# A change to a kernel

A Trainium2 kernel in Tile. Each change is traced through the code before it is run; then its result is given, and at the end why.

## The kernel

This version passes the check below. Parts that the changes do not touch are left out, as marked.

~~~python
from contextlib import ExitStack
import concourse.bass as bass
import concourse.tile as tile
from concourse import mybir
from concourse.bass import ds
from concourse.masks import make_identity
from concourse._compat import with_exitstack
F32 = mybir.dt.float32
BF16 = mybir.dt.bfloat16
I32 = mybir.dt.int32
AF = mybir.ActivationFunctionType
OP = mybir.AluOpType
AX = mybir.AxisListType
DVE = mybir.EngineType.DVE
PSUM = bass.MemoryType.PSUM
DRAM = bass.MemoryType.DRAM
P = 128
# ... lines 18 to 22 left out
CC = P * TC
NL = CC // P
WC = 144
WS = 32
CAP = 32
GS = 5
J = 6
SLACK = 64
NOWHERE = 99.0
@with_exitstack
def gnn_kernel(ctx, tc, x, src, dst, ea, ew, W1, b1, W2, b2, fcw, fcrw, attn, loopw, out):
    nc = tc.nc
    N, D = x.shape
    E = src.shape[0]
    assert D == P
    NB = -(-N // P)
    NP = max(N + WC, NB * P)
# ... lines 40 to 45 left out
    CF, crem = divmod(E, CC)
    assert crem % TC == 0 and 0 < crem
    NC = CF + 1
    assert 9 <= NC <= 64
    batches, c0 = [], 0
# ... lines 51 to 54 left out
    NT = len(batches)
    GP = N // P // 4
    BP = 4 * GP
    HB = BP // 2
    G = GP + GS
    F = 5
    NF = G * F + GS
    firsts = [min(max(c * CC * N // E, 0), N - 1) for c in range(NC)]
    lows = [max(f - SLACK, 0) for f in firsts]
    highs = [min(f + SLACK, N - 1) for f in firsts]
    NK = max(min(h + WC - 1, N - 1) // P - l // P + 1 for l, h in zip(lows, highs))
    NK = min(NK, NB)
    blos = [min(l // P, NB - NK) for l in lows]
    const = ctx.enter_context(tc.tile_pool(name="const", bufs=1))
    dram = ctx.enter_context(tc.tile_pool(name="dram", bufs=1, space=DRAM))
    keep = ctx.enter_context(tc.tile_pool(name="keep", bufs=1))
    g1 = dram.tile([N, D], F32, name="g1")
    g2 = dram.tile([N, D], F32, name="g2")
    x1d = dram.tile([N, D], F32, name="x1d")
    zd = dram.tile([N, D], F32, name="zd")
    asd_d = dram.tile([NB * P, 2], F32, name="asd_d")
    md = dram.tile([NB * P, 1], F32, name="md")
    masks = dram.tile([NC, P, GP * P], BF16, name="masks")
# ... lines 78 to 108 left out
    before = const.tile([P, P], F32, name="before")
    behind = const.tile([P, P], F32, name="behind")
    for to in (before, behind):
# ... lines 112 to 137 left out
    swt = keep.tile([P, NC, G], F32, name="swt")
# ... lines 139 to 150 left out
    same = keep.tile([P, NT, P + 1], BF16, name="same")
    last = keep.tile([P, NT, P], BF16, name="last")
# ... lines 153 to 157 left out
    def load_rows(eng, to, of):
        cut = CF // 16 * 16
        body = of[0 : CF * CC].rearrange("(s c) -> s c", c=CC)
        if cut:
            eng.dma_start(to[0:cut, :], body[0:cut, :])
        if cut < CF:
            eng.dma_start(to[cut:CF, :], body[cut:CF, :])
        eng.dma_start(to[CF:NC, 0:crem], of[None, CF * CC : E])
        eng.dma_start(to[CF:NC, crem:CC, None], of[None, E - 1 : E, None].to_broadcast([1, CC - crem, 1]))
    def store_blocks(eng, table, of, b0, n):
        b1_ = min(b0 + n, NB)
        full = min(b1_, NB - 1)
        if full > b0:
            eng.dma_start(table[b0 * P : full * P, :].rearrange("(b p) f -> p b f", p=P), of[:, : full - b0, :])
        if b1_ == NB:
            eng.dma_start(table[(NB - 1) * P : N, :], of[:tail, NB - 1 - b0, :])
    def load_blocks(to, of):
        full = (NB - 1) * P
        nc.scalar.dma_start(to[:, : NB - 1, :], of[0:full, :].rearrange("(b p) f -> p b f", p=P))
        nc.scalar.dma_start(to[:tail, NB - 1, :], of[full:N, :])
    def by_partition(pool, put, cut):
        for t0 in range(0, TC, 8):
# ... lines 180 to 182 left out
            put(slice(t0, t0 + 8), ps[:, :, :NC].rearrange("p t c -> p c t"))
# ... lines 184 to 189 left out
    def cbase_of(c):
        return nc.values_load(cbase_r[0:1, c : c + 1], engines=[DVE], min_val=lows[c], max_val=highs[c],
                              skip_runtime_bounds_check_because=safe)
    def load_some(eng, to, of, b0, n):
        full = min(b0 + n, NB - 1)
        if full > b0:
            eng.dma_start(to[:, : full - b0, :], of[b0 * P : full * P, :].rearrange("(b p) f -> p b f", p=P))
        if b0 + n >= NB:
            eng.dma_start(to[:tail, NB - 1 - b0, :], of[(NB - 1) * P : N, :])
    def transpose_blocks(pool, to, of, first=0, count=NB):
        for b0 in range(first, min(first + count, NB), 4):
# ... lines 201 to 204 left out
            n = sum(nb for _, nb in some)
            nc.scalar.copy(to[:, b0 * P : b0 * P + n], ps[:, :n])
    def invert(deg, pool, ps_pool):
# ... lines 208 to 210 left out
        nc.vector.tensor_scalar(dinv, pos, -1.0, 1.0, op0=OP.mult, op1=OP.add)
# ... lines 212 to 217 left out
        nc.vector.tensor_scalar(fix, fix, -0.5, 1.5, op0=OP.mult, op1=OP.add)
        nc.vector.tensor_mul(dinv, dinv, fix)
        nc.vector.tensor_mul(dinv, dinv, pos)
        ps = ps_pool.tile([NB, P], F32, name="mm")
# ... lines 222 to 225 left out
    def by_dinv(acc, b0, n, pool):
        w = min(n * P, N - b0 * P)
# ... lines 228 to 232 left out
    def scaled(acc, pool):
        rows = [by_dinv(acc, b0, 4, pool) for b0 in range(0, NB, 4)]
        for r in rows:
            next(r)
            next(r, None)
    def split_parts(to, of, pool, eng=nc.gpsimd):
        left = pool.tile([P, 4, D], F32, name="low", bufs=2)[:, : to.shape[1]]
# ... lines 240 to 243 left out
    def table_of(inT, w, table, hot, acc, pool, wp, beside=None):
        nc.vector.memset(acc[:, N:], 0.0)
        for b0 in range(0, NB, 4):
            some = blocks[b0 : b0 + 4]
            ps = pool.tile([P, 4, D], F32, name="mm")
            st = wp.tile([P, 4, D], F32, name="rows", bufs=2)
# ... lines 250 to 253 left out
            if hot is not None and b0 < BP:
                split_parts(hot[:, b0 : b0 + 4], st, wp)
# ... lines 256 to 258 left out
            n = sum(nb for _, nb in some)
            nc.scalar.copy(acc[:, b0 * P : b0 * P + n], ps[:, :n])
            if beside:
                beside()
# ... lines 263 to 281 left out
    def whole(some, b0):
        n = sum(nb == P for _, nb in some)
        return [(P, slice(0, n))] * (n > 0) + [(some[-1][1], slice(n, n + 1))] * (n < len(some))
    def x1_of(acc, b0, n, xp, pool, to_hot):
        some = blocks[b0 : b0 + n]
        w = sum(nb for _, nb in some)
        at = slice(b0 * P, b0 * P + w)
        xt = xp.tile([P, 4, D], F32, name="xt")
        load_some(nc.sync, xt, x, b0, n)
        scale = by_dinv(acc, b0, n, xp)
        next(scale)
        yield
        next(scale, None)
        nc.scalar.activation(acc[:, at], acc[:, at], AF.Sigmoid, bias=cols[:, 1:2])
        yield
        ps = pool.tile([P, 4, D], F32, name="mm")
# ... lines 298 to 302 left out
        yield from normed(xt, some, b0, xp)
        store_blocks(nc.sync, x1d, xt, b0, n)
        yield
        x1T = xp.tile([P, 512], F32, name="x1T")
        ps = pool.tile([P, 512], F32, name="mm")
# ... lines 308 to 311 left out
        st = xp.tile([P, 4, D], F32, name="zrows")
# ... lines 313 to 322 left out
        store_blocks(nc.sync, zd, st, b0, n)
        yield
        ps = pool.tile([P, 512], F32, name="mm")
        nc.tensor.matmul(ps[:, :w], wfl, x1T[:, :w], start=True, stop=True)
        nc.scalar.copy(acc[:, at], ps[:, :w])
        if to_hot and b0 < BP:
            m = min(n, BP - b0)
            part = xp.tile([P, 4, 3, D], BF16, name="part", bufs=1)
            nc.scalar.copy(part[:, :m, 0, :], st[:, :m])
            yield
            left = xp.tile([P, 4, D], F32, name="low")[:, :m]
            nc.vector.tensor_sub(left, st[:, :m], part[:, :m, 0, :])
            nc.vector.tensor_copy(part[:, :m, 1, :], left)
            nc.vector.tensor_sub(part[:, :m, 2, :], left, part[:, :m, 1, :])
            nc.sync.dma_start(hz[:, b0 : b0 + m], part[:, :m])
    def out_of(sum_x, sum_r, b0, n, xp, pool, tag):
        some = blocks[b0 : b0 + n]
        fin = xp.tile([P, 4, D], F32, name="fin", bufs=1)
        load_some(nc.sync, fin, x1d, b0, n)
        yield
        agg = pool.tile([P, 4, D], F32, name="agg", tag=tag)
        for b, nb in some:
# ... lines 345 to 367 stand in the diff
                steps -= 1
    def node_masks(c, wp):
        wm = wp.tile([P, G, WC], F32, name="wm")
        nc.vector.tensor_tensor(wm, iota[:, None, :WC].to_broadcast([P, G, WC]),
                                sdst[:, c, :, None].to_broadcast([P, G, WC]), op=OP.is_equal)
        return wm
    def pick(c, mask, hot, table, ps_g, wp, gots=4, fars=12, between=None):
        rows = []
        if between:
            wm = node_masks(c, wp)
        for g0 in range(0, GP, 4):
            n = min(4, GP - g0)
            ps = ps_g.tile([P, 4, D], F32, name="g")
            for g in range(n):
                for k in range(3):
                    for q in range(4):
                        nc.tensor.matmul(ps[32 * q : 32 * q + 32, g, :],
                                         mask[:, (g0 + g) * P + 32 * q : (g0 + g) * P + 32 * q + 32],
                                         hot[:, 4 * (g0 + g) + q, k, :], start=k == 0, stop=k == 2)
            got = wp.tile([P, 4, D], F32, name="got", bufs=gots)
            for g in range(n):
                nc.scalar.activation(got[:, g, :], ps[:, g, :], AF.Copy, scale=swt[:, c, g0 + g : g0 + g + 1])
            rows += [got[:, g, :] for g in range(n)]
            if between:
                between(g0 // 4)
        for g in range(GS):
            got = wp.tile([P, D], F32, name="far", bufs=fars)
            nc.gpsimd.indirect_dma_start(
                out=got, out_offset=None, in_=table[:, :],
                in_offset=bass.IndirectOffsetOnAxis(ap=sidx[:, c, g : g + 1], axis=0))
            rows.append(got)
        if not between:
            wm = node_masks(c, wp)
        return c, rows, wm
    def weigh(held):
        c, rows, wm = held
        for g in range(GP, G):
            nc.scalar.activation(wm[:, g, :], wm[:, g, :], AF.Copy, scale=swt[:, c, g : g + 1])
    PARTS = -(-GP // 4)
    def scattering(held, ps_w, count=PARTS):
        c, rows, wm = held
        ps = ps_w.tile([P, WC], F32, name="win")
        for g in range(G):
            nc.tensor.matmul(ps, rows[g], wm[:, g, :], start=g == 0, stop=g == G - 1)
            if (g + 1) * count // G > g * count // G:
                yield ps
    def scatter(held, ps_w):
        return next(scattering(held, ps_w, 1))
    def add_in(acc, c, ps):
        at = cbase_of(c)
        nc.vector.tensor_add(acc[:, ds(at, WC)], acc[:, ds(at, WC)], ps)
    rightA = ctx.enter_context(ExitStack())
    accp1 = rightA.enter_context(tc.tile_pool(name="accp1", bufs=1, side="right"))
    edges = ctx.enter_context(ExitStack())
    ed = edges.enter_context(tc.tile_pool(name="ed", bufs=1, side="right"))
# ... lines 423 to 426 left out
    rec = ed.tile([P, NC, TC, F], BF16, name="rec")
    v3 = ed.tile([P, NC, J, 3], BF16, name="v3")
    bpj = ed.tile([P, NC], F32, name="bpj")
    with tc.tile_pool(name="prep", bufs=1) as prep, tc.tile_pool(name="ps_p", bufs=3, space=PSUM) as ps_mm, \
            tc.tile_pool(name="ps_s", bufs=2, space=PSUM) as ps_sm:
        dst_i = prep.tile([NC, CC], I32, name="dst_i")
        src_i = prep.tile([NC, CC], I32, name="src_i")
        ew_f = prep.tile([NC, CC], F32, name="ew_f")
# ... lines 435 to 440 left out
        for to, of in ((w1, W1), (w2, W2), (wf, fcw), (wfr, fcrw), (wl, loopw)):
# ... lines 442 to 445 left out
        dst_f = prep.tile([NC, CC], F32, name="dst_f")
        nc.vector.tensor_copy(dst_f, dst_i)
        src_f = prep.tile([NC, CC], F32, name="src_f")
        nc.gpsimd.tensor_copy(src_f, src_i)
        nc.vector.tensor_tensor(dst_i[:, : CC - 1], dst_f[:, : CC - 1], dst_f[:, 1:], op=OP.is_gt)
        nc.vector.tensor_reduce(odd[:NC, 0:1], dst_i[:, : CC - 1], AX.X, OP.max)
        ends = prep.tile([NC, 2], F32, name="ends")
        nc.vector.tensor_reduce(ends[:, 0:1], dst_f, AX.X, OP.min)
        nc.vector.tensor_reduce(ends[:, 1:2], dst_f, AX.X, OP.max)
# ... lines 455 to 463 left out
        for c in range(NC):
            nc.gpsimd.memset(lim[:, 0, c : c + 1], float(lows[c]))
# ... lines 466 to 474 left out
        nc.vector.tensor_reduce(odd[0:1, 1:2], bad.rearrange("o k c -> o (k c)"), AX.X, OP.max)
# ... lines 476 to 488 left out
        nc.vector.tensor_scalar(pw, pad, -1.0, 1.0, op0=OP.mult, op1=OP.add)
# ... lines 490 to 494 left out
        nc.vector.tensor_reduce(odd[:, 5:6], dl.rearrange("p c t -> p (c t)"), AX.X, OP.max)
        nc.vector.tensor_scalar(odd[:, 5:6], odd[:, 5:6], float(J), None, op0=OP.is_ge)
        nc.vector.tensor_copy(dlb, dl)
        nc.vector.tensor_scalar_add(bpj, relc[:, :, 0], float(J))
        v = prep.tile([P, NC, J], F32, name="v")
        eq = prep.tile([P, NC, TC], F32, name="eq")
        for j in range(J):
            nc.vector.scalar_tensor_tensor(eq, dl, float(j), wts, op0=OP.is_equal, op1=OP.mult)
            nc.vector.tensor_reduce(v[:, :, j], eq, AX.X, OP.add)
# ... lines 504 to 508 left out
        nc.vector.tensor_copy(rec[:, :, :, 0], k_i)
        nc.gpsimd.tensor_copy(rec[:, :, :, 1], relc)
# ... lines 511 to 517 left out
        for to in (blk, grp):
            nc.vector.tensor_scalar(to[:, NC - 1, :], to[:, NC - 1, :], p99[:, 0:1], None, op0=OP.add)
        parts(lambda k: rec[:, :, :, 2 + k], wts, nc.gpsimd)
        d_i = prep.tile([P, NC], I32, name="d_i")
        d_f = prep.tile([P, NC], F32, name="d_f")
        nc.vector.tensor_tensor(d_i, relc[:, :, 0], bb[:, 0, :], op=OP.add)
        nc.vector.tensor_scalar(d_i, d_i, 7, None, op0=OP.arith_shift_right)
        nc.vector.tensor_tensor(d_f, d_i, bb[:, 1, :], op=OP.subtract)
        nc.vector.tensor_tensor(oh5, iota[:, None, :NK].to_broadcast([P, NC, NK]),
                                d_f[:, :, None].to_broadcast([P, NC, NK]), op=OP.is_equal)
        ps = ps_mm.tile([P, 4, D], F32, name="mm")
# ... lines 529 to 532 left out
        for k, to in enumerate((wfT[:, :D], wfrT, wfl, ar_row)):
# ... lines 534 to 538 left out
    hot = hotp.enter_context(tc.tile_pool(name="hot", bufs=1)).tile([P, BP, 3, D], BF16, name="hot")
# ... lines 540 to 543 left out
    sp = sorting.enter_context(tc.tile_pool(name="sort", bufs=2))
    ps_r = sorting.enter_context(tc.tile_pool(name="ps_r", bufs=1, space=PSUM))
    ps_c = sorting.enter_context(tc.tile_pool(name="ps_c", bufs=1, space=PSUM))
# ... lines 547 to 549 left out
    def sort():
        for c0 in range(0, NC, BATCH):
            cs = range(c0, min(c0 + BATCH, NC))
            n = len(cs)
            some = slice(c0, c0 + n)
            rank = sp.tile([P, BATCH, TC], F32, name="rank")
            for c in cs:
# ... lines 557 to 566 left out
                for h in range(2):
                    ks = slice(h * HB, h * HB + HB)
                    full = ps[:, h, : HB * TC].rearrange("p (k t) -> p k t", t=TC)
# ... lines 570 to 595 left out
            pre = ps_c.tile([P, 2, BATCH], F32, name="rec")
# ... lines 597 to 613 left out
            slots = sp.tile([P, BATCH, NF], F32, name="slots")
            for c in cs:
                ohm = sp.tile([P, P, TC], BF16, name="ohm")
# ... lines 617 to 620 left out
                put = sp.tile([P, TC, NF], BF16, name="put")
# ... lines 622 to 626 left out
                ps = ps_c.tile([P, NF], F32, name="rec")
                for t in range(TC):
                    nc.tensor.matmul(ps, ohm[:, :, t], put[:, t, :], start=t == 0, stop=t == TC - 1)
                nc.scalar.copy(slots[:, c - c0, :], ps)
                yield
            field = slots[:, :n, : G * F].rearrange("p c (g f) -> p c g f", f=F)
            sr = sp.tile([P, BATCH * GP], BF16, name="sr")
            nc.vector.tensor_copy(sr[:, : n * GP].rearrange("p (c g) -> p c g", g=GP), field[:, :, :GP, 0])
            ps = ps_c.tile([BATCH * GP, P], F32, name="rec")
            nc.tensor.matmul(ps[: n * GP, :], sr[:, : n * GP], identb, start=True, stop=True)
            srT = sp.tile([BATCH * GP, P], BF16, name="srT")
            nc.vector.tensor_copy(srT[: n * GP, :], ps[: n * GP, :])
            nc.sync.dma_start(srd[some, :].rearrange("c (g s) -> (c g) s", s=P), srT[: n * GP, :])
            nc.vector.tensor_copy(sdst[:, some, :], field[:, :, :, 1])
            nc.vector.tensor_add(swt[:, some, :], field[:, :, :, 2], field[:, :, :, 3])
            nc.vector.tensor_add(swt[:, some, :], swt[:, some, :], field[:, :, :, 4])
            nc.vector.scalar_tensor_tensor(sidx[:, some, :], slots[:, :n, G * F :], float(P), field[:, :, GP:, 0],
                                           op0=OP.mult, op1=OP.add)
            yield
    done = [0]
    work = sort()
    def sort_to(steps):
        while done[0] < steps:
            done[0] += 1
            next(work)
# ... lines 652 to 654 left out
    with tc.tile_pool(name="xs0", bufs=1) as xp, tc.tile_pool(name="ps_d", bufs=3, space=PSUM) as ps_mm, \
            tc.tile_pool(name="ps_dw", bufs=2, space=PSUM) as ps_w:
        xT = xp.tile([P, NP], F32, name="xT")
        for b0 in range(0, NB, 8):
            xs0 = xp.tile([P, 8, D], F32, name="xs0", bufs=3)
# ... lines 660 to 663 left out
        for c in range(NC):
            m = xp.tile([P, WJ], BF16, name="dm", bufs=3)
            nc.vector.tensor_scalar(m, iotab, bpj[:, c : c + 1], None, op0=OP.is_equal)
            ps = ps_w.tile([3, WC], F32, name="win")
            for j in range(J):
                nc.tensor.matmul(ps, v3[:, c, j, :], m[:, J - j : J - j + WC], start=j == 0, stop=j == J - 1)
            at = cbase_of(c)
            nc.vector.tensor_add(deg3[:, ds(at, WC)], deg3[:, ds(at, WC)], ps)
            sort_to(steps_to(0) * (c + 1) // NC)
        deg = xp.tile([P, NB], F32, name="deg")
        nc.vector.memset(deg, 1.0)
        ps = ps_w.tile([P, NB], F32, name="win")
# ... lines 676 to 679 left out
        invert(deg, xp, ps_mm)
        table_of(xT, w1, g1, hot, acc1, ps_mm, xp, lambda: sort_to(min(done[0] + 1, steps_to(NC - 1))))
    with tc.tile_pool(name="conv", bufs=2) as wp, tc.tile_pool(name="ps_g", bufs=3, space=PSUM) as ps_g, \
            tc.tile_pool(name="ps_w", bufs=2, space=PSUM) as ps_w:
        rows_in = {}
        def slot_rows(c):
            if c < NC:
                rows_in[c] = wp.tile([P, GP * P], BF16, name="mask", bufs=4)
                nc.sync.dma_start(rows_in[c], srd[c : c + 1, :].to_broadcast([P, GP * P]))
        def slot_masks(c):
            mask = rows_in.pop(c)
            nc.vector.tensor_scalar(mask, mask, iotap, None, op0=OP.is_equal)
            nc.sync.dma_start(masks[c], mask)
            return mask
        start, total = done[0], steps_to(NC - 1)
# ... lines 695 to 697 left out
        mask, held, win = slot_masks(0), None, None
        for c in range(NC):
            to = min(total, start + -(-(total - start) * (c + 1) // max(NC - BATCH, 1)))
            to = max(to, steps_to(min(c + 2, NC - 1)))
            sort_to((done[0] + to + 1) // 2)
            if win is not None:
                add_in(acc1, c - 2, win)
            new = pick(c, mask, hot, g1, ps_g, wp, 6, 12)
            sort_to(to)
            slot_rows(c + 2)
            if c + 1 < NC:
                mask = slot_masks(c + 1)
            if held is not None:
                weigh(held)
                win = scatter(held, ps_w)
            held = new
        add_in(acc1, NC - 2, win)
        weigh(held)
        add_in(acc1, NC - 1, scatter(held, ps_w))
    sorting.close()
    edges.close()
    with tc.tile_pool(name="rows1", bufs=4) as xp:
        scaled(acc1, xp)
# ... lines 721 to 723 left out
    acc2 = leftB.enter_context(tc.tile_pool(name="accp2", bufs=1)).tile([P, NP], F32, name="acc2")
    with tc.tile_pool(name="tab2", bufs=2) as wp, tc.tile_pool(name="ps_t", bufs=3, space=PSUM) as ps_mm:
        table_of(acc1, w2, g2, hot, acc2, ps_mm, wp)
    rightA.close()
    with tc.tile_pool(name="conv2", bufs=2) as wp, tc.tile_pool(name="arp", bufs=2) as ap_, \
            tc.tile_pool(name="rows2", bufs=1) as rp, tc.tile_pool(name="x1p", bufs=2) as xp, \
            tc.tile_pool(name="ps_g2", bufs=4, space=PSUM) as ps_g, \
            tc.tile_pool(name="ps_w2", bufs=2, space=PSUM) as ps_w, tc.tile_pool(name="ps_m2", bufs=2, space=PSUM) as ps_mm:
        def row_work():
            h_i = rp.tile([P, NT, P + 2], I32, name="h_i", tag="i")
            nc.gpsimd.memset(h_i, -1)
            for b, (c0, n) in enumerate(batches):
                at = lambda r: (c0 * NL + r - 1) * P - 1
                rows = [r for r in range(n * NL + 2) if at(r) >= 0 and at(r) + P + 2 <= E]
                r0, m = rows[0], len(rows)
                nc.sync.dma_start(h_i[r0 : r0 + m, b, :], bass.AP(tensor=dst.tensor, offset=dst.offset + at(r0), ap=[[P, m], [1, P + 2]]))
                if b == 0:
                    nc.sync.dma_start(h_i[1:2, b, 1:], dst[None, 0 : P + 1])
                if b == NT - 1:
                    for r in range(r0 + m, n * NL + 2):
                        if at(r) < E:
                            nc.sync.dma_start(h_i[r : r + 1, b, : E - at(r)], dst[None, at(r) : E])
            yield
            h_f = rp.tile([P, NT, P + 2], F32, name="h_f", tag="f")
# ... lines 748 to 750 left out
            nc.vector.tensor_scalar(last, same[:, :, 1:], -1.0, 1.0, op0=OP.mult, op1=OP.add)
            filled = rp.tile([P, NT], F32, name="filled")
            nc.vector.tensor_reduce(filled, same[:, :, 1:P], AX.X, OP.min)
            nc.vector.tensor_reduce(odd[:, 3:4], filled, AX.X, OP.max)
            yield
            d_i = rp.tile([NC, CC], I32, name="d_i", tag="i")
            load_rows(nc.sync, d_i, dst)
            yield
            d_f = rp.tile([NC, CC], F32, name="d_f", tag="f")
# ... lines 760 to 776 left out
            nc.vector.tensor_reduce(odd[:NC, 2:3], d_f, AX.X, OP.max)
            nc.vector.tensor_scalar(odd[:NC, 2:3], odd[:NC, 2:3], float(WS), None, op0=OP.is_ge)
# ... lines 779 to 781 left out
            for s in range(NL // 2):
                q = s % 4
                nc.tensor.matmul(ps[WS * q : WS * q + WS, s // 4, :NC], offc[:, s : s + 1].to_broadcast([NC, WS]),
                                 ident[:NC, :NC], start=True, stop=True)
            nc.vector.tensor_scalar(place, ps[:, :, :NC], iotaq, None, op0=OP.add)
            yield
            s_i = rp.tile([NC, CC], I32, name="s_i", tag="i")
# ... lines 789 to 791 left out
            s_b = rp.tile([NC, CC], BF16, name="s_b")
# ... lines 793 to 795 left out
            s_j = rp.tile([NC, CC], I32, name="s_j", tag="i")
# ... lines 797 to 803 left out
        def edge_dots(c, et):
            n = P if c < CF else crem // TC
            nc.vector.tensor_mul(et[:n], et[:n], ar_row[:n, None, :].to_broadcast([n, TC, D]))
            nc.vector.tensor_reduce(dots[:n, c, :], et[:n], AX.X, OP.add)
        nc.gpsimd.memset(asd, 0.0)
        pieces = Pieces(lambda b0, n: x1_of(acc2, b0, n, xp, ps_mm, True))
        held = None
        slots_of, ets = {}, {}
        def load_chunk(c):
            if c < NC:
                slots_of[c] = wp.tile([P, GP * P], BF16, name="mask", bufs=3)
                nc.sync.dma_start(slots_of[c], masks[c])
                n = P if c < CF else crem // TC
                ets[c] = ap_.tile([P, TC, D], F32, name="et")
                nc.sync.dma_start(ets[c][:n], ea[c * CC : c * CC + n * TC, :].rearrange("(p t) f -> p t f", t=TC))
        with tc.manual_schedule():
            load_chunk(0)
            for c in range(NC):
                ready = lows[max(c - 1, 0)]
# ... lines 823 to 841 stand in the diff
            weigh(held)
            add_in(acc2, NC - 1, scatter(held, ps_w))
            pieces.go(N, 999)
        nc.sync.dma_start(asd_d[:, :].rearrange("(b p) k -> p b k", p=P), asd)
        nc.vector.memset(adp, 0.0)
        left = rp.tile([P, 2, NB], F32, name="left")
        nc.vector.tensor_copy(left, asd.rearrange("p b k -> p k b"))
        parts(lambda k: adp[:, :, k, :NB], left, nc.vector)
    right_r = ctx.enter_context(ExitStack())
    sum_r = right_r.enter_context(tc.tile_pool(name="sumr", bufs=1, side="right")).tile([P, NP], F32, name="sum_r")
# ... lines 852 to 860 stand in the diff
        nc.sync.dma_start(adgd[None, 0:P], zero)
        nc.sync.dma_start(adgd[None, (NC * NL + 1) * P :], zero)
        a_d = lp.tile([P, 3, J, NB], BF16, name="a_d", bufs=1)
        for j in range(J):
            ps = ps_c.tile([P, 3, NB], F32, name="rec")
            nc.tensor.matmul(ps, wide[:, P + j : 2 * P + j], adp[:, 1, :, :NB], start=True, stop=j == 0)
            if j:
                nc.tensor.matmul(ps, wide[:, j : P + j], adp[:, 1, :, 1:], start=False, stop=True)
            nc.scalar.copy(a_d[:, :, j, :], ps)
        rks = {}
        HC = CC // 2
        def sources(i):
            if i < 2 * NC:
                rks[i] = lp.tile([P, HC], BF16, name="rk", bufs=3)
                nc.sync.dma_start(rks[i], srow[i // 2, None, i % 2 * HC : (i % 2 + 1) * HC].to_broadcast([P, HC]))
        def ends(c0, n):
            dk = lp.tile([P, 4 * P], BF16, name="dk", bufs=1)
# ... lines 878 to 884 stand in the diff
                    nc.tensor.matmul(ps[:, c], dk[:, c * P : (c + 1) * P], a_d[:, k, :, lo : lo + NK], start=k == 0, stop=k == 2)
            yield
            got = lp.tile([P, 4, J, NK], F32, name="got", bufs=1)
            near = lp.tile([P, 4, J], F32, name="near", bufs=1)
            adg = lp.tile([P, 4, TC], F32, name="adg")
            one = lp.tile([P, 4, TC], F32, name="one", bufs=1)
            nc.vector.tensor_tensor(got[:, :n], ps[:, :n], oh5[:, c0 : c0 + n, None, :].to_broadcast([P, n, J, NK]), op=OP.mult)
            nc.vector.tensor_reduce(near[:, :n, :], got[:, :n], AX.X, OP.add)
            for j in range(J):
                to = one if j else adg
                nc.vector.scalar_tensor_tensor(to[:, :n], dlb[:, c0 : c0 + n, :], float(j),
                                               near[:, :n, j : j + 1].to_broadcast([P, n, TC]), op0=OP.is_equal, op1=OP.mult)
                nc.vector.tensor_add(adg[:, :n], one[:, :n] if j else dots[:, c0 : c0 + n, :], adg[:, :n])
            nc.sync.dma_start(adgd[P + c0 * CC : P + (c0 + n) * CC].rearrange("(c p t) -> p c t", p=P, t=TC), adg[:, :n])
        def starts(c):
            for h in range(2):
                of = slice(h * NL // 2, (h + 1) * NL // 2)
                sources(2 * c + h + 2)
                mk = rks.pop(2 * c + h)
                nc.vector.tensor_scalar(mk, mk, iotap, None, op0=OP.is_equal)
# ... lines 905 to 910 stand in the diff
                        nc.tensor.matmul(ps[:, s, :], mk[:, s * P : (s + 1) * P], adp[:, 0, k, :NB], start=k == 0, stop=k == 2)
                yield
                sel = lp.tile([P, NL // 2, NB], F32, name="sel", bufs=1)
                nc.vector.tensor_mul(sel, ps, ohb.rearrange("p b s -> p s b"))
                nc.vector.tensor_reduce(asr[:, 1 + c * NL + of.start : 1 + c * NL + of.stop], sel, AX.X, OP.add)
        ready = {}
        def softmax(b):
            c0, n = batches[b]
# ... lines 919 to 925 stand in the diff
            part_ = lp.tile([P, P], F32, name="part", bufs=1)
            full_ = lp.tile([P, P], F32, name="full", bufs=1)
            bias_ = lp.tile([P, P], F32, name="bias", bufs=1)
            sm_ = lp.tile([P, 4], F32, name="sm")
            e, part, full, bias, sm = (t[:R] for t in (e_, part_, full_, bias_, sm_))
            first, go, end = same[:R, b, :P], same[:R, b, 1:], last[:R, b, :]
# ... lines 932 to 938 stand in the diff
                nc.vector.tensor_copy(sm[:, k : k + 1], ps[:R])
# ... lines 940 to 951 stand in the diff
            nc.vector.tensor_tensor_scan(part, bias, e, sm[:, 0:1], op0=OP.add, op1=OP.max)
            yield from spread(part, 1)
            nc.vector.tensor_sub(e, e, full)
# ... lines 955 to 960 stand in the diff
            nc.vector.tensor_tensor_scan(part, first, e, sm[:, 2:3], op0=OP.mult, op1=OP.add)
            yield from spread(part, 3)
            nc.vector.tensor_scalar_max(full, full, 1.0)
# ... lines 964 to 970 stand in the diff
            yield
            aw = lp.tile([P, MB * NL], F32, name="aw")
            nc.scalar.copy(aw[:, : n * NL], ps[:, 1 : R - 1])
            al3 = lp.tile([P, MB, TC, 3], BF16, name="al3")
            parts(lambda k: al3[:, :n, :, k], al[:, :n, :], nc.vector)
            ready[b] = al3, aw.rearrange("p (c s) -> p c s", s=NL)
        def scores():
            for b, (c0, n) in enumerate(batches):
                c0, c1 = c0 + (b > 0), min(c0 + n, NC - 1)
                for c in range(c0, c1 + 1, 4):
                    yield from ends(c, min(4, c1 + 1 - c))
                for c in range(c0, c1 + 1):
# ... lines 983 to 998 stand in the diff
            nc.vector.tensor_tensor(ohg, iotab[:, None, :G].to_broadcast([P, TC, G]),
                                    pg[:, c, :, None].to_broadcast([P, TC, G]), op=OP.is_equal)
# ... lines 1001 to 1022 stand in the diff
            nc.vector.tensor_mul(ms, ms, aw[:, i, :, None].to_broadcast([P, NL, WS]))
# ... lines 1024 to 1029 stand in the diff
                    for q in range(4):
# ... lines 1031 to 1037 stand in the diff
            if ng:
# ... lines 1039 to 1084 stand in the diff
    SG = max(k for k in range(1, P + 1) if E % k == 0)
    with tc.tile_pool(name="slow", bufs=1) as sl, tc.tile_pool(name="ps_o", bufs=2, space=PSUM) as ps_mm, \
            tc.tile_pool(name="ps_y2", bufs=1, space=PSUM) as ps_m2:
        nc.vector.tensor_reduce(odd[:, 6:7], spilled, AX.X, OP.max)
        nc.vector.tensor_scalar(odd[:, 6:7], odd[:, 6:7], float(GS * P), None, op0=OP.is_gt)
        nc.vector.tensor_reduce(odd[:, 7:8], odd[:, 0:7], AX.X, OP.max)
        ps = ps_mm.tile([1, P], F32, name="mm")
        nc.tensor.transpose(ps, odd[:, 7:8], ident)
        any_ = sl.tile([1, 1], F32, name="any_")
        nc.vector.tensor_reduce(any_, ps, AX.X, OP.max)
# ... lines 1095 to 1100 left out
        def over_edges(table, acc):
            with tc.For_i(0, E, SG) as e:
                d_i = column(dst, e, I32, "d_i")
                w_e = column(ew, e, F32, "w_e")
                if table is None:
# ... lines 1106 to 1113 left out
                with tc.For_i(0, NB * P, P) as at:
# ... lines 1115 to 1118 left out
                    nc.vector.tensor_add(acc[:, ds(at, P)], acc[:, ds(at, P)], ps)
                    nc.vector.tensor_scalar_sub(d_f, d_f, float(P))
        def scores(e, with_max):
# ... lines 1122 to 1126 left out
            for k, i in enumerate((s_i, d_i)):
# ... lines 1128 to 1134 left out
            nc.vector.tensor_reduce(sc, pr, AX.X, OP.add)
# ... lines 1136 to 1148 left out
            nc.gpsimd.indirect_dma_start(out=zr, out_offset=None, in_=zd[:, :],
                                         in_offset=bass.IndirectOffsetOnAxis(ap=s_i, axis=0))
            return d_f, zr, er, sc
        with tc.If(slow > 0):
            own = sl.tile([P, NP], F32, name="own_s")
            sum_x = sl.tile([P, NP], F32, name="sum_x")
            sum_r = sl.tile([P, NP], F32, name="sum_rs")
# ... lines 1156 to 1175 left out
            table_of(sum_x, w2, g2, None, own, ps_mm, sl)
            over_edges(g2, own)
            for b0 in range(0, NB, 4):
                for _ in x1_of(own, b0, 4, sl, ps_mm, False):
# ... lines 1180 to 1183 left out
            with tc.For_i(0, E, SG) as e:
                d_f, _, _, sc = scores(e, False)
                with tc.For_i(0, NB, 1) as b:
# ... lines 1187 to 1193 left out
                    nc.vector.tensor_reduce(top1, ps, AX.X, OP.max)
# ... lines 1195 to 1198 left out
            nc.vector.memset(sum_r, 0.0)
            nc.vector.memset(den, 0.0)
            with tc.For_i(0, E, SG) as e:
                d_f, zr, er, sc = scores(e, True)
                with tc.For_i(0, NB * P, P) as at:
                    m = sl.tile([SG, P], F32, name="m")
                    nc.vector.tensor_scalar(m, iota[:SG, :P], d_f[:, 0:1], sc[:, 0:1], op0=OP.is_equal, op1=OP.mult)
                    for to, of in ((sum_x, zr), (sum_r, er), (den, ones)):
                        ps = ps_m2.tile([P, P], F32, name="mm2")
                        nc.tensor.matmul(ps, of[:SG, :], m, start=True, stop=True)
                        nc.vector.tensor_add(to[:, ds(at, P)], to[:, ds(at, P)], ps)
# ... lines 1210 to 1212 left out
            for to in (sum_x, sum_r):
                nc.vector.tensor_mul(to, to, den)
            nc.vector.tensor_add(sum_x, sum_x, own)
            for b0 in range(0, NB, 4):
                for _ in out_of(sum_x, sum_r, b0, 4, sl, ps_m2, "mm2"):
# ... lines 1218 to 1220 left out
def kernel(**inputs):
# ... lines 1222 to 1226 left out
    for name in _INS:
        a = _np.ascontiguousarray(inputs[name])
        arrays[f"in_{name}_dram"] = a
        args.append(nc.dram_tensor(f"in_{name}_dram", a.shape, mybir.dt.from_np(a.dtype), kind="ExternalInput").ap())
# ... lines 1231 to 1235 left out
~~~

## The check

Each version is built for the chip and then run in the instruction-level simulator with its race detector on. The run must end, and the outputs must be finite and agree with the reference within bounds. A version can fail by a data race, a semaphore race, a deadlock, NaN or inf, wrong values, a read of memory that it has not written, or a refusal by the build. The simulator fills memory that was never written with NaN and refuses most reads of bytes that still belong to an earlier tile. Tile gives a tile its slot at its first write; tiles of one tag take their slots in the order in which the code first writes them, while other ready work may be reordered; a deadlock over slots is found when the kernel is built.

## Change 1, to the kernel above

~~~diff
--- before.py
+++ after.py
@@ -345,23 +345,25 @@
             of = slice(b * P, b * P + nb)
             nc.tensor.matmul(agg[:nb, b - b0, :], sum_r[:, of], wfrT, start=True, stop=False)
             nc.tensor.matmul(agg[:nb, b - b0, :], sum_x[:, of], ident, start=False, stop=True)
+        yield
         for p, k in whole(some, b0):
             nc.vector.scalar_tensor_tensor(fin[:p, k, :], agg[:p, k, :], 0.0, fin[:p, k, :], op0=OP.max, op1=OP.add)
         yield
         yield from normed(fin, some, b0, xp)
         store_blocks(nc.sync, out, fin, b0, n)
     class Pieces:
-        def __init__(self, start):
+        def __init__(self, start, early=True):
             self.ahead = [(min((b0 + n) * P, N), start(b0, n)) for b0, n in groups]
-            self.at = None
-            next(self.ahead[0][1])
+            self.at, self.early = None, early
+            if early:
+                next(self.ahead[0][1])
         def go(self, low, steps):
             while steps > 0:
                 if self.at is None:
                     if not self.ahead or self.ahead[0][0] > low:
                         return
                     self.at = self.ahead.pop(0)[1]
-                    if self.ahead:
+                    if self.ahead and self.early:
                         next(self.ahead[0][1])
                 if next(self.at, self) is self:
                     self.at = None
@@ -823,19 +825,15 @@
                 load_chunk(c + 1)
                 if held is not None:
                     weigh(held)
-                    adding = scattering(held, ps_w)
-                wins = []
-                def between(i):
-                    if held is not None:
-                        wins.append(next(adding))
-                    if i == PARTS // 2:
-                        pieces.go(ready, 1)
-                new = pick(c, slots_of.pop(c), hot, g2, ps_g, wp, 6, between=between)
+                new = pick(c, slots_of.pop(c), hot, g2, ps_g, wp, 6)
+                pieces.go(ready, 1)
+                if held is not None:
+                    win = scatter(held, ps_w)
                 edge_dots(c, ets.pop(c))
                 next(rows_of, None)
                 pieces.go(ready, 1)
                 if held is not None:
-                    add_in(acc2, c - 1, wins[-1])
+                    add_in(acc2, c - 1, win)
                 held = new
             for _ in rows_of:
                 pass
@@ -852,9 +850,9 @@
     nc.gpsimd.memset(sum_r, 0.0)
     with tc.tile_pool(name="look", bufs=2) as lp, tc.tile_pool(name="conv3", bufs=2) as wp, \
             tc.tile_pool(name="mov", bufs=2) as mp, tc.tile_pool(name="outp", bufs=2) as xp, \
-            tc.tile_pool(name="ps_g3", bufs=3, space=PSUM) as ps_g, tc.tile_pool(name="ps_w3", bufs=1, space=PSUM) as ps_w, \
+            tc.tile_pool(name="ps_g3", bufs=2, space=PSUM) as ps_g, tc.tile_pool(name="ps_w3", bufs=1, space=PSUM) as ps_w, \
             tc.tile_pool(name="ps_r3", bufs=1, space=PSUM) as ps_r, tc.tile_pool(name="ps_k3", bufs=1, space=PSUM) as ps_k, \
-            tc.tile_pool(name="ps_c3", bufs=2, space=PSUM) as ps_c:
+            tc.tile_pool(name="ps_s3", bufs=1, space=PSUM) as ps_s, tc.tile_pool(name="ps_c3", bufs=2, space=PSUM) as ps_c:
         MB = max(n for _, n in batches)
         zero = lp.tile([1, P], F32, name="zero", bufs=1)
         nc.vector.memset(zero, 0.0)
@@ -878,7 +876,8 @@
             nc.sync.dma_start(dk[:, : n * P], drow[c0 : c0 + n, :].rearrange("(o c) p -> o (c p)", o=1).to_broadcast([P, n * P]))
             yield
             nc.vector.tensor_scalar(dk[:, : n * P], dk[:, : n * P], iotap, None, op0=OP.is_equal)
-            ps = ps_c.tile([P, 4, J, NK], F32, name="rec")
+            yield
+            ps = ps_s.tile([P, 4, J, NK], F32, name="rec")
             for c in range(n):
                 lo = blos[c0 + c]
                 for k in range(3):
@@ -905,6 +904,7 @@
                 ohb = lp.tile([P, NB, NL // 2], BF16, name="ohb")
                 nc.vector.tensor_tensor(ohb, iota_t[:, :NB, : NL // 2], blks[:, c, None, of].to_broadcast([P, NB, NL // 2]),
                                         op=OP.is_equal)
+                yield
                 ps = ps_k.tile([P, NL // 2, NB], F32, name="k")
                 for s in range(NL // 2):
                     for k in range(3):
@@ -919,7 +919,8 @@
             R = n * NL + 2
             ad = lp.tile([P, P], F32, name="ad", bufs=1)
             nc.sync.dma_start(ad[:R, :], adgd[c0 * CC : c0 * CC + R * P].rearrange("(r j) -> r j", j=P))
-            ps = ps_c.tile([P, P], F32, name="rec")
+            yield
+            ps = ps_s.tile([P, P], F32, name="rec")
             nc.tensor.transpose(ps[:R, :], asr[:, c0 * NL : c0 * NL + R], ident)
             yield
             e_ = lp.tile([P, P], F32, name="e", bufs=1)
@@ -932,7 +933,7 @@
             nc.vector.tensor_add(e, ps[:R, :], ad[:R, :])
             nc.vector.scalar_tensor_tensor(e, e, SLOPE, e, op0=OP.mult, op1=OP.max)
             def moved(k, of, way):
-                ps = ps_c.tile([P, 1], F32, name="rec")
+                ps = ps_s.tile([P, 1], F32, name="rec")
                 nc.tensor.matmul(ps[:R], way[:R, :R], of, start=True, stop=True)
                 return ps
             def took(k, ps):
@@ -940,12 +941,14 @@
             def spread(of, k):
                 nc.vector.tensor_tensor(of, of, end, op=OP.mult)
                 nc.vector.tensor_tensor_scan(full[:, ::-1], go[:, ::-1], of[:, ::-1], 0.0, op0=OP.mult, op1=OP.add)
+                yield
                 ps = moved(k, full[:, 0:1], behind)
                 yield
                 took(k, ps)
                 nc.vector.tensor_tensor_scan(full[:, ::-1], go[:, ::-1], of[:, ::-1], sm[:, k : k + 1], op0=OP.mult, op1=OP.add)
             nc.vector.tensor_scalar(bias, first, 1.0, BIG, op0=OP.subtract, op1=OP.mult)
             nc.vector.tensor_tensor_scan(part, bias, e, -BIG, op0=OP.add, op1=OP.max)
+            yield
             ps = moved(0, part[:, P - 1 :], before)
             yield
             took(0, ps)
@@ -955,6 +958,7 @@
             nc.scalar.activation(e, e, AF.Exp)
             yield
             nc.vector.tensor_tensor_scan(part, first, e, 0.0, op0=OP.mult, op1=OP.add)
+            yield
             ps = moved(2, part[:, P - 1 :], before)
             yield
             took(2, ps)
@@ -964,7 +968,8 @@
             nc.vector.reciprocal(full, full)
             nc.vector.tensor_mul(e, e, full)
             nc.sync.dma_start(shd[c0 * CC : (c0 + n) * CC].rearrange("(r j) -> r j", j=P), e_[1 : R - 1, :])
-            ps = ps_c.tile([P, P], F32, name="rec")
+            yield
+            ps = ps_s.tile([P, P], F32, name="rec")
             nc.tensor.transpose(ps[:, :R], e, ident[:R, :R])
             al = lp.tile([P, MB, TC], F32, name="al", bufs=1)
             nc.sync.dma_start(al[:, :n, :], shd[c0 * CC : (c0 + n) * CC].rearrange("(c p t) -> p c t", p=P, t=TC))
@@ -983,16 +988,16 @@
                     yield from starts(c)
                 yield from softmax(b)
                 yield
+        def steps_of(b):
+            n = min(batches[b][0] + batches[b][1], NC - 1) - batches[b][0] + (b == 0)
+            return 3 * -(-n // 4) + 4 * n + 16
         for i in range(2):
             sources(i)
         steps = scores()
         next(steps)
         for b0 in range(0, BP, GP):
             nc.scalar.dma_start(hot[:, b0 : b0 + GP], hz[:, b0 : b0 + GP])
-        def deal(count):
-            for _ in range(count):
-                next(steps, None)
-        def shares(c, al3, i):
+        def share_masks(c, al3, i):
             ohm = mp.tile([P, P, TC], BF16, name="ohm", bufs=1)
             nc.vector.tensor_tensor(ohm, iota_t, pm[:, c, None, :].to_broadcast([P, P, TC]), op=OP.is_equal)
             ohg = mp.tile([P, TC, G], BF16, name="ohg", bufs=1)
@@ -1001,22 +1006,25 @@
             put = mp.tile([P, TC, G, 3], BF16, name="put", bufs=1)
             nc.vector.tensor_tensor(put, ohg[:, :, :, None].to_broadcast([P, TC, G, 3]),
                                     al3[:, i, :, None, :].to_broadcast([P, TC, G, 3]), op=OP.mult)
+            return ohm, put
+        def shares(ohm, put):
             ps = ps_c.tile([P, G, 3], F32, name="rec")
             for t in range(TC):
                 nc.tensor.matmul(ps, ohm[:, :, t], put[:, t], start=t == 0, stop=t == TC - 1)
-            nc.vector.tensor_reduce(swt[:, c, :], ps, AX.X, OP.add)
-        def edge_part(c, aw, i):
-            k = min(NL, -(-(E - c * CC) // P))
-            full = k if c < CF else crem // P
-            ets = []
-            for s0 in range(0, k, NL // 2):
-                et = mp.tile([P, NL // 2, D], F32, name="et", bufs=3)
+            return ps
+        edges_in = {}
+        def load_edges(i):
+            c, s0 = i // 2, i % 2 * (NL // 2)
+            k = -(-(E - c * CC) // P)
+            if c < NC and s0 < k:
+                full = NL if c < CF else crem // P
+                edges_in[i] = et = mp.tile([P, NL // 2, D], F32, name="et", bufs=3)
                 e0, m = c * CC + s0 * P, min(max(full - s0, 0), NL // 2)
                 if m:
                     nc.sync.dma_start(et[:, :m, :], ea[e0 : e0 + m * P, :].rearrange("(s p) f -> p s f", p=P))
                 if s0 <= full < min(k, s0 + NL // 2):
                     nc.sync.dma_start(et[: crem % P, m, :], ea[e0 + m * P : E, :])
-                ets.append(et)
+        def edge_masks(c, aw, i):
             ms = mp.tile([P, NL, WS], F32, name="ms", bufs=1)
             nc.vector.tensor_tensor(ms, iota[:, None, :WS].to_broadcast([P, NL, WS]),
                                     rels[:, c, :, None].to_broadcast([P, NL, WS]), op=OP.is_equal)
@@ -1024,6 +1032,10 @@
             pl = mp.tile([P, NL // 8, WC], F32, name="pl", bufs=1)
             nc.vector.tensor_tensor(pl, iota[:, None, :WC].to_broadcast([P, NL // 8, WC]),
                                     place[:, :, c : c + 1].to_broadcast([P, NL // 8, WC]), op=OP.is_equal)
+            return ms, pl
+        def edge_sums(c, ms):
+            k = min(NL, -(-(E - c * CC) // P))
+            full = k if c < CF else crem // P
             ps = ps_r.tile([P, NL // 8, D], F32, name="r")
             for g in range(NL // 8):
                 for half in range(2):
@@ -1031,7 +1043,8 @@
                         s = 8 * g + 2 * q + half
                         if s < k:
                             p = P if s < full else crem % P
-                            nc.tensor.matmul(ps[WS * q : WS * q + WS, g, :], ms[:p, s, :], ets[g][:p, s % 8, :], start=half == 0,
+                            nc.tensor.matmul(ps[WS * q : WS * q + WS, g, :], ms[:p, s, :],
+                                             edges_in[2 * c + g][:p, s % 8, :], start=half == 0,
                                              stop=half == 1 or s + 1 == k)
             sw = mp.tile([P, NL // 8, D], F32, name="sw")
             ng, rest = divmod((k + 1) // 2, 4)
@@ -1039,46 +1052,84 @@
                 nc.scalar.copy(sw[:, :ng, :], ps[:, :ng, :])
             if rest:
                 nc.scalar.copy(sw[: WS * rest, ng, :], ps[: WS * rest, ng, :])
+            return sw, [P] * ng + ([WS * rest] if rest else [])
+        def edge_places(sw, sizes, pl):
             ps = ps_c.tile([P, WC], F32, name="rec")
-            sizes = [P] * ng + ([WS * rest] if rest else [])
             for g, p in enumerate(sizes):
                 nc.tensor.matmul(ps, sw[:p, g, :], pl[:p, g, :], start=g == 0, stop=g == len(sizes) - 1)
             return ps
-        pieces = Pieces(lambda b0, n: out_of(acc2, sum_r, b0, n, xp, ps_c, "rec"))
-        held = None
+        POINTS = 2 * PARTS + 2
+        spots = []
         for b, (c0, n) in enumerate(batches):
+            more = steps_of(b + 1) if b + 1 < NT else 0
+            last_ = POINTS * max(n - 1, 1)
+            spots += [min(more, -(-more * (k + 1) // last_)) - min(more, -(-more * k // last_)) for k in range(POINTS * n)]
+        spots = iter(spots)
+        def deal():
+            for _ in range(next(spots)):
+                next(steps, None)
+        def batch_of(c):
+            b = next(b for b, (c0, n) in enumerate(batches) if c0 <= c < c0 + n)
             while b not in ready:
-                deal(1)
-            al3, aw = ready[b]
-            more = 2 * (batches[b + 1][1] + 1) + 14 if b + 1 < NT else 0
-            done, points = 0, 0
-            for c in range(c0, c0 + n):
-                def beside():
-                    nonlocal done, points
-                    points += 1
-                    to = min(more, -(-more * points // (4 * max(n - 1, 1))))
-                    deal(to - done)
-                    done = to
-                mask = wp.tile([P, GP * P], BF16, name="mask", bufs=2)
-                nc.sync.dma_start(mask, masks[c])
-                shares(c, al3, c - c0)
-                beside()
-                new = pick(c, mask, hot, zd, ps_g, wp, fars=11)
-                beside()
+                next(steps)
+            return *ready[b], c - batches[b][0]
+        masks_in = {}
+        def load_masks(c):
+            if c < NC:
+                masks_in[c] = wp.tile([P, GP * P], BF16, name="mask", bufs=2)
+                nc.sync.dma_start(masks_in[c], masks[c])
+        pieces = Pieces(lambda b0, n: out_of(acc2, sum_r, b0, n, xp, ps_c, "rec"), False)
+        while 0 not in ready:
+            next(steps)
+        with tc.manual_schedule():
+            load_masks(0)
+            load_edges(0)
+            al3, aw, i = batch_of(0)
+            nc.vector.tensor_reduce(swt[:, 0, :], shares(*share_masks(0, al3, i)), AX.X, OP.add)
+            held = edge = None
+            for c in range(NC):
+                load_masks(c + 1)
+                load_edges(2 * c + 1)
+                load_edges(2 * c + 2)
+                aw, i = batch_of(c)[1:]
+                low = lows[max(c - 1, 0)]
+                wins, now, adding = [], {}, None
                 if held is not None:
                     weigh(held)
-                    win = scatter(held, ps_w)
-                ps = edge_part(c, aw, c - c0)
-                beside()
+                    adding = scattering(held, ps_w)
+                def between(part):
+                    deal()
+                    if adding is not None:
+                        wins.append(next(adding))
+                    if part == 0:
+                        if edge is not None:
+                            now["sum"] = edge_places(*edge)
+                        now["edge"] = edge_masks(c, aw, i)
+                    elif part == 1:
+                        if edge is not None:
+                            add_in(sum_r, c - 1, now["sum"])
+                        pieces.go(low, 1)
+                        if c + 1 < NC:
+                            al3, _, k = batch_of(c + 1)
+                            now["share"] = share_masks(c + 1, al3, k)
+                    deal()
+                new = pick(c, masks_in.pop(c), hot, zd, ps_g, wp, 4, 11, between)
+                if c + 1 < NC:
+                    shared = shares(*now["share"])
+                deal()
+                ms, pl = now["edge"]
+                edge = *edge_sums(c, ms), pl
+                if c + 1 < NC:
+                    nc.vector.tensor_reduce(swt[:, c + 1, :], shared, AX.X, OP.add)
                 if held is not None:
-                    add_in(acc2, c - 1, win)
+                    add_in(acc2, c - 1, wins[-1])
                 held = new
-                add_in(sum_r, c, ps)
-                pieces.go(lows[c], 1)
-                beside()
-        weigh(held)
-        add_in(acc2, NC - 1, scatter(held, ps_w))
-        pieces.go(N, 999)
+                deal()
+                pieces.go(low, 1)
+            add_in(sum_r, NC - 1, edge_places(*edge))
+            weigh(held)
+            add_in(acc2, NC - 1, scatter(held, ps_w))
+            pieces.go(N, 999)
     right_r.close()
     leftB.close()
     hotp.close()
~~~

### Trace

1. Hunks in order.
- `out_of`: a `yield` after the `agg` matmuls, so `agg` (tag `rec` in `ps_c`) lives across one step.
- `Pieces`: an `early` flag that drops the prefetch of the next piece.
- conv2 loop: `pick` without `between`, then `scatter(held, ps_w)` whole. Touches `got` (6), `far` (12), `wm` (2), `win` (2).
- conv3 pools: `ps_g3` from 3 to 2, new `ps_s3` with 1.
- `ends`, `starts`, `softmax`, `moved`, `spread`: more yields, and `rec` tiles move from `ps_c` to `ps_s`.
- `steps_of`; `shares` split into `share_masks` and `shares`; `edge_part` split into `load_edges`, `edge_masks`, `edge_sums`, `edge_places`.
- Main loop rewritten under `manual_schedule`: `spots`, `deal`, `load_masks`, `between`, `pick(..., 4, 11, between)`, `low = lows[max(c - 1, 0)]`.

2. PSUM banks in conv3: g 2, w 1, r 1, k 1, s 1, c 2, which makes 8. The Trainium skill page "PSUM — Partial Sum Buffer" gives 8 banks of 2 KiB per partition. No shape changes, and `[P, 4, D]` F32 is exactly 2048 bytes. It fits with none spare. The SBUF tiles keep their shapes and `bufs`.

3. Sizes. `ets[g][:p, s % 8]` with halves of `NL // 2` gives NL = TC = 16 and CC = 2048. `R = n * NL + 2 <= 128` gives n <= 7. N is not printed, so PARTS is not known directly. The printed counts fit PARTS = 3: 6 `got` slots are 2 × 3, and 4 are 3 + 1. The trace uses PARTS = 3 with GP = 12, G = 17 as the worked numbers.

4. conv2: can `got` run out? `held` keeps 3 tiles and `pick` writes 3 more before `scatter` reads the held ones, 6 of 6. `far` needs 5 + 5 = 10 of 12. `wm` needs held plus new, 2 of 2. `weigh(held)` still precedes `scatter`. `win` is read by `add_in(acc2, c - 1, win)` in the same trip. With PARTS = 4 the need would be 8, above the 6 slots; the deciding size is left out.

5. conv3: `got` with 4 slots. `scattering` yields where `(g + 1) * 3 // 17` steps up, at g = 5, 11, 16. Trip 1 holds 3 tiles, and new part 0 takes the fourth slot. `between(0)` reads rows 0 to 5 and frees the first held tile, which new part 1 takes. `between(1)` reads rows 6 to 11 and frees two more. Each wait points back in code order. `far`: the held 5 are read by `between(2)` before the new 5 are gathered. `win` has one slot, and `add_in(acc2, c - 1, wins[-1])` frees it before the next `scattering` begins. `next(adding)` is called PARTS times against PARTS yields.

6. `ps_c`, 2 slots, three users in the main loop. `now["sum"]` is written at part 0 and read by `add_in(sum_r, c - 1, ...)` at part 1, before `pieces.go`. `shared` is written after `pick` and read by the `tensor_reduce`, before the closing `pieces.go`. Case one: `agg` is written at part 1, `shared` takes the other slot, and the closing `go` reads `agg`. Case two: `agg` is written at the closing `go`, the next `now["sum"]` takes the other slot, and part 1 reads both. After the loop `edge_places(*edge)` may sit beside `agg`. The peak is 2 in every case.

7. `ps_s`, 1 slot. In `ends` the `tensor_tensor` into `got` reads `ps` before the generator moves on. In `softmax` `tensor_add(e, ps[:R, :], ad[:R, :])` precedes `moved(0, ...)`. Each `took(k, ps)` precedes the next `moved`. The copy into `aw` precedes the next batch's `ends`. Only the `steps` generator uses this pool, so one tile is live at a time.

8. Single-slot SBUF tiles. `pl` of chunk c-1 is read by `edge_places(*edge)` on the line before `edge_masks(c, ...)` writes the next one. `ms` is read by `edge_sums(c, ms)` in its own trip. `ohm` and `put` are written at part 1 and read by `shares` after `pick`. `fin` has `bufs=1`; with `early=False` the next piece's load starts only after `self.at` is exhausted, that is after `store_blocks`. That flag removes the self-wait a prefetch would create.

9. Prefetches. `et` has 3 slots: trip 0 holds 0, 1, 2; trip 1 loads 3 and 4 after `edge_sums(0)` has read 0 and 1, and holds 2, 3, 4. On the last trip `load_edges(2 * NC)` is cut by `c < NC`, and the second half loads only if `s0 < k`. `edge_sums` indexes `edges_in[2 * c + g]` only under `s < k` with s >= 8g, so the key exists. It reads `[:p]` with `p = crem % P` on the tail line, which the second DMA writes. `mask` holds c and c+1, 2 of 2.

10. `swt`. Column 0 is written before the loop. Column c+1 is written at the end of trip c and first read by `pick(c + 1)`. `weigh(held)` reads column c-1. VectorE reducing a PSUM tile into SBUF is the same operand pair as before.

11. Is a piece read before its sums are complete? At part 1 of trip c, `acc2` holds chunks up to c-2 and `sum_r` up to c-1. The remaining chunks add at `cbase >= lows[c - 1]`. A piece starts only if its end is at most `low = lows[c - 1]`, so its columns are final. The last chunk's two `add_in` calls precede `pieces.go(N, 999)`.

12. `spots` and pacing. `deal` is called twice per part and twice after, 2 × 3 + 2 = 8 = POINTS per chunk, so the iterator lasts exactly. The printed yields are 3 per `ends`, 4 per `starts`, 13 in `softmax` and 1 closing. That is 14 against the 16 in `steps_of`, so the generator gains 2 steps a batch. Can batch b+2 claim an `aw` or `al3` slot (2 each) while b is in use? With 7 chunks a batch has 6 + 28 + 14 = 48 steps, those tiles are written in the last one, and even about ten batches would give a lead near 20. The lead stays short of that write. The batch sizes are left out; much smaller batches would narrow the margin. Past the end, `next(steps, None)` absorbs the surplus, and `batch_of` covers any shortfall.

13. Ordering. No semaphore is written by hand, and every tile dependency is tracked as before. `win` accumulates in its own bank while other matmuls target other pools, so no foreign `start=True` clears its bits. The slow path drains `out_of` fully, and the new `yield` changes nothing there.

14. Weighing. No fault is certain. The possible one is a slot deadlock on `got` if PARTS were 4, which the counts 6 and 4 argue against. The riskiest new access is the fourth `got` slot in conv3, closed by `wins.append(next(adding))` freeing a held tile at each part. The forecast is a pass.

Verdict before the run: it passes the check (chance of passing: 73 in 100).

### Result

The version passed the check. It also gave the right result on a Trainium2 chip.

## Why change 1 passed

A near version deadlocked:

~~~text
DeadlockException: Deadlock detected!
Tile fin_30047 (needed by I-30048, InstDMACopy from kernel.py::196) is waiting for a slot of tag 'fin' (without tag= or offset=, a tile's tag is its name) of pool 'outp' (bufs=1); all of that tag's slots are held by fin_26930.
Tile far_31331 (needed by I-31334, InstDMACopy from kernel.py::396) is waiting for a slot of tag 'far' (without tag= or offset=, a tile's tag is its name) of pool 'conv3' (bufs=11); all of that tag's slots are held by far_30512, far_30516, far_30520, far_30524, far_30528, far_30923, far_30927, far_30931, far_30935, far_30939, far_31327.
[cut]
~~~

From that version to this one:

~~~diff
--- before.py
+++ after.py
@@ -353,8 +353,9 @@
         store_blocks(nc.sync, out, fin, b0, n)
     class Pieces:
-        def __init__(self, start):
+        def __init__(self, start, early=True):
             self.ahead = [(min((b0 + n) * P, N), start(b0, n)) for b0, n in groups]
-            self.at = None
-            next(self.ahead[0][1])
+            self.at, self.early = None, early
+            if early:
+                next(self.ahead[0][1])
         def go(self, low, steps):
             while steps > 0:
@@ -363,5 +364,5 @@
                         return
                     self.at = self.ahead.pop(0)[1]
-                    if self.ahead:
+                    if self.ahead and self.early:
                         next(self.ahead[0][1])
                 if next(self.at, self) is self:
@@ -1078,5 +1079,5 @@
                 masks_in[c] = wp.tile([P, GP * P], BF16, name="mask", bufs=2)
                 nc.sync.dma_start(masks_in[c], masks[c])
-        pieces = Pieces(lambda b0, n: out_of(acc2, sum_r, b0, n, xp, ps_c, "rec"))
+        pieces = Pieces(lambda b0, n: out_of(acc2, sum_r, b0, n, xp, ps_c, "rec"), False)
         while 0 not in ready:
             next(steps)
~~~

The tightest place is `fin = xp.tile([P, 4, D], F32, name="fin", bufs=1)` in `out_of`: one slot, written by `load_some(nc.sync, fin, ...)` and last read by `store_blocks(nc.sync, out, fin, b0, n)`. The rule comes from the code and the message: a one-slot tag takes no new tile until the holder's last reader has run.

In the near version `go` pops a piece and at once calls `next(self.ahead[0][1])`, so the next piece's load stands on `nc.sync` ahead of the store that frees the slot. The message shows it: `fin_30047` (I-30048, a DMA) waits for tag `fin`, `bufs=1`, held by `fin_26930`. The `far_31331` wait, with 11 slots held, is likely downstream of that stall; `fars=11` is the same in both versions.

Passing `False` for `early` makes `if self.ahead and self.early` skip the prefetch, so a load is written only after the previous piece's store.

The kernel before the change had both the prefetch and `bufs=1`, but its loop stood outside `tc.manual_schedule()`; likely the load could be held back there while the store went first. In the conv2 loop the prefetch stays under `manual_schedule`, protected by `x1p` with `bufs=2` for `xt`: current plus next, 2 of 2.

The trace in hindsight. Step 8 decided it: with `early=False` the next `fin` load follows `store_blocks`. It did not say why the earlier kernel survived the same prefetch, and step 14 ranked the fourth `got` slot as the riskiest access, while the near version died on `fin`.

Steps 3 to 5 rested on a guess, PARTS = 3 with GP = 12, since N is not printed. Step 12's "about ten batches" rested on left-out batch sizes, and step 13's absence of hand-written semaphores on left-out lines. The pass settles both open doubts for these inputs: no slot deadlock on `got`, and none on `aw` or `al3`. Other sizes: not run.

To carry over. When a loop is moved under `tc.manual_schedule()`, list each prefetch that writes a tile early and count the tiles of that tag live at that line against `bufs`; a `bufs=1` tile must have its last read written before the next tile's first write if both are on one engine whose order the region fixes.
